# Filler matmuls on the tensor engine at the start of the front, expert and attention stages

A Trainium2 kernel in raw Bass, reviewed for correctness before it was run.

## The reference

~~~python
import numpy as np
import jax
import jax.numpy as jnp
def _softmax(x, axis=-1):
    return jax.nn.softmax(x, axis=axis)
def _gelu(x):
    return jax.nn.gelu(x, approximate=True)
def _silu(x):
    return jax.nn.silu(x)
def _sigmoid(x):
    return jax.nn.sigmoid(x)
def _layernorm(x, axis=-1, eps=1e-05):
    m = jnp.mean(x, axis=axis, keepdims=True)
    v = jnp.var(x, axis=axis, keepdims=True)
    return (x - m) / jnp.sqrt(v + eps)
def _scatter_add(tgt, idx, src, axis=0):
    return tgt.at[idx].add(src)
def _segment_sum(src, seg, n):
    return jax.ops.segment_sum(src, seg, n)
kernel_name = 'mk_prb_d1_jaxref_r4_b30741'
def setup_inputs(seed: int=0):
    np.random.seed(seed)
    _w = jnp.asarray
    def _L0_attn_setup():
        import jax, jax.numpy as jnp
        import numpy as np
        import math
        D_MODEL = 256
        NUM_HEADS = 16
        def alibi_slopes(num_heads):
            x = (2 ** 8) ** (1.0 / num_heads)
            return jnp.array([1.0 / x ** (i + 1) for i in range(num_heads)], dtype=jnp.float32)
        key = jax.random.key(seed)
        k1, k2 = jax.random.split(key)
        x = jax.random.normal(k1, (4, 512, D_MODEL), dtype=jnp.float32)
        W_kqv = jax.random.normal(k2, (3 * D_MODEL, D_MODEL), dtype=jnp.float32) * (1.0 / math.sqrt(D_MODEL))
        return {'x': x, 'W_kqv': W_kqv}
    _L0_attn_in = _L0_attn_setup()
    def _L0_ffn_setup():
        import jax, jax.numpy as jnp
        import numpy as np
        B, S, D = (1, 512, 256)
        E, K, F = (8, 2, 352)
        NS = 2
        SCALE = 2.5
        def _swiglu_mlp(x, wg, wu, wd):
            return jax.nn.silu(x @ wg) * (x @ wu) @ wd
        key = jax.random.key(seed)
        ks = jax.random.split(key, 8)
        s = 0.02
        return {'hidden_states': jax.random.normal(ks[0], (B, S, D), jnp.float32), 'gate_w': jax.random.normal(ks[1], (E, D), jnp.float32) * s, 'w_gate': jax.random.normal(ks[2], (E, D, F), jnp.float32) * s, 'w_up': jax.random.normal(ks[3], (E, D, F), jnp.float32) * s, 'w_down': jax.random.normal(ks[4], (E, F, D), jnp.float32) * s, 'sw_gate': jax.random.normal(ks[5], (D, F * NS), jnp.float32) * s, 'sw_up': jax.random.normal(ks[6], (D, F * NS), jnp.float32) * s, 'sw_down': jax.random.normal(ks[7], (F * NS, D), jnp.float32) * s}
    _L0_ffn_in = _L0_ffn_setup()
    _d = {'L0_attn_x': _L0_attn_in['x'], 'L0_attn_W_kqv': _L0_attn_in['W_kqv'], 'L0_ffn_gate_w': _L0_ffn_in['gate_w'], 'L0_ffn_w_gate': _L0_ffn_in['w_gate'], 'L0_ffn_w_up': _L0_ffn_in['w_up'], 'L0_ffn_w_down': _L0_ffn_in['w_down'], 'L0_ffn_sw_gate': _L0_ffn_in['sw_gate'], 'L0_ffn_sw_up': _L0_ffn_in['sw_up'], 'L0_ffn_sw_down': _L0_ffn_in['sw_down']}
    _x0 = _d['L0_attn_x']
    _d['L0_attn_x'] = jax.random.normal(jax.random.fold_in(jax.random.key(seed), 1), (8, 1024, 256), dtype=_x0.dtype)
    del _x0
    return _d
def reference(L0_attn_x, L0_attn_W_kqv, L0_ffn_gate_w, L0_ffn_w_gate, L0_ffn_w_up, L0_ffn_w_down, L0_ffn_sw_gate, L0_ffn_sw_up, L0_ffn_sw_down):
    def _L0_attn_ref(x, W_kqv):
        import jax, jax.numpy as jnp
        import numpy as np
        import math
        D_MODEL = 256
        NUM_HEADS = 16
        def alibi_slopes(num_heads):
            x = (2 ** 8) ** (1.0 / num_heads)
            return jnp.array([1.0 / x ** (i + 1) for i in range(num_heads)], dtype=jnp.float32)
        B, S, D = x.shape
        H = NUM_HEADS
        hd = D // H
        scale = math.sqrt(D)
        kqv = x @ W_kqv.T
        k_, q_, v_ = jnp.split(kqv, 3, axis=-1)
        q = q_.reshape(B, S, H, hd).transpose(0, 2, 1, 3)
        k = k_.reshape(B, S, H, hd).transpose(0, 2, 1, 3)
        v = v_.reshape(B, S, H, hd).transpose(0, 2, 1, 3)
        pos = jnp.arange(S)
        rel = pos[None, :] - pos[:, None]
        bias = alibi_slopes(H)[:, None, None] * rel.astype(jnp.float32)
        score = jnp.einsum('bhsd,bhnd->bhsn', q, k) / scale + bias[None]
        attn = jax.nn.softmax(score, axis=-1)
        out = jnp.einsum('bhsn,bhnd->bhsd', attn, v)
        return out.transpose(0, 2, 1, 3).reshape(B, S, D)
    def _L0_ffn_ref(hidden_states, gate_w, w_gate, w_up, w_down, sw_gate, sw_up, sw_down):
        import jax, jax.numpy as jnp
        import numpy as np
        B, S, D = (1, 512, 256)
        E, K, F = (8, 2, 352)
        NS = 2
        SCALE = 2.5
        def _swiglu_mlp(x, wg, wu, wd):
            return jax.nn.silu(x @ wg) * (x @ wu) @ wd
        identity = hidden_states
        x = hidden_states.reshape(-1, hidden_states.shape[-1])
        T = x.shape[0]
        logits = x.astype(jnp.float32) @ gate_w.astype(jnp.float32).T
        scores = jax.nn.softmax(logits, axis=-1)
        topk_w, topk_i = jax.lax.top_k(scores, K)
        topk_w = topk_w / (topk_w.sum(-1, keepdims=True) + 1e-20) * SCALE
        combine = jnp.zeros((T, E), jnp.float32).at[jnp.arange(T)[:, None], topk_i].set(topk_w)
        g = jax.nn.silu(jnp.einsum('td,edf->etf', x, w_gate)) * jnp.einsum('td,edf->etf', x, w_up)
        expert_out = jnp.einsum('etf,efd->etd', g, w_down)
        y = jnp.einsum('te,etd->td', combine, expert_out).astype(x.dtype)
        y = y.reshape(identity.shape)
        return y + _swiglu_mlp(identity, sw_gate, sw_up, sw_down)
    x = L0_attn_x
    xn = _layernorm(x, axis=-1)
    x = x + _L0_attn_ref(xn, L0_attn_W_kqv) + _L0_ffn_ref(xn, L0_ffn_gate_w, L0_ffn_w_gate, L0_ffn_w_up, L0_ffn_w_down, L0_ffn_sw_gate, L0_ffn_sw_up, L0_ffn_sw_down)
    return x
_drawn_inputs = setup_inputs
def setup_inputs(seed=0):
    import zlib
    import numpy as np
    out = dict(_drawn_inputs(seed))
    spreads = {}
    factors = {}
    for name, (base, spread) in spreads.items():
        noise = np.random.default_rng([zlib.crc32(name.encode()), seed]).standard_normal(out[name].shape)
        drawn = base * np.exp(spread * noise) if base else spread * noise
        out[name] = jnp.asarray(drawn.astype(out[name].dtype))
    for name, factor in factors.items():
        out[name] = (out[name] * factor).astype(out[name].dtype)
    return out
~~~

## The kernel before

This version passed the check below.

Parts that the change does not touch are left out, as marked.

~~~python
from contextlib import ExitStack
import numpy as np
import concourse.bass as bass
from concourse import mybir
F32 = mybir.dt.float32
F32R = mybir.dt.float32r
I32 = mybir.dt.int32
ALU = mybir.AluOpType
ACT = mybir.ActivationFunctionType
AX = mybir.AxisListType
ds = bass.ds
P = 128
B, S, D = 8, 1024, 256
T = B * S
H, HD = 16, 16
E, F = 8, 352
NS = 2
EA = E + NS
KD = D // P
FC = [128, 128, 96]
NBLK = T // P
TT = 512
TB = TT // P
NT = T // TT
MOE_TILES = 2 * T // P + E
EPS = 1e-5
ROUTE_SCALE = 2.5
GU = 2 * F
DN = len(FC) * D
GROUPS = B * H // 4
GH = 4
HQ = S // 2
NK = S // P
VW = 32
# ... lines 35 to 57 left out
def build(nc, x, wqkv, gate_wt, w_gate, w_up, w_down, sw_gate, sw_up, sw_down, ident_in, tri_in, ali, out):
    with ExitStack() as kernel_ctx:
        def dram(name, shape, dt=F32):
            return nc.dram_tensor(name, shape, dt, kind="Internal").ap()
# ... lines 62 to 71 left out
        def sb(name, shape, dt=F32):
            return kernel_ctx.enter_context(nc.sbuf_tensor(name, shape, dt))
        keep = dict(
            ctx=kernel_ctx,
            ident=sb("ident", [P, P]),
            logits=sb("logits", [P, NBLK * E]),
            pick=sb("pick", [P, 2, NBLK]),
# ... lines 79 to 83 left out
        with ExitStack() as early_ctx:
            def sb(name, shape, dt=F32):
                return early_ctx.enter_context(nc.sbuf_tensor(name, shape, dt))
            keep.update(
                raw_gu=sb("wgu_lo", [P, KD * E * GU], F32R),
                raw_dn=sb("wdn_lo", [P, E * DN], F32R),
                raw_in=kernel_ctx.enter_context(nc.semaphore("raw_in")),
# ... lines 91 to 113 left out
def stage(nc, ctx, keep):
    def sb(name, shape, dt=F32):
        return ctx.enter_context(nc.sbuf_tensor(name, shape, dt))
    def ps(name, shape, dt=F32):
        return ctx.enter_context(nc.psum_tensor(name, shape, dt))
    def sem(name):
        return keep["ctx"].enter_context(nc.semaphore(name))
    return sb, ps, sem
def front(nc, keep, scratch, x, wqkv, gate_wt, sw_gate, sw_up, sw_down, w_gate, w_up, w_down, ident_in, tri_in, ali):
    with ExitStack() as ctx:
        sb, ps, sem = stage(nc, ctx, keep)
        ident, logits, pick, slot, count, em8 = (keep[k] for k in ("ident", "logits", "pick", "slot", "count", "em8"))
        raw_gu, raw_dn = keep["raw_gu"], keep["raw_dn"]
        FS = NS * F
        SC = FS // P + 1
        SL = FS - (SC - 1) * P
        UP0 = FS + SL
        DT = TB * E
        w_hi, w_lo = (sb(n, [P, KD, 3 * D + E], F32R) for n in ("w_hi", "w_lo"))
        s_gu = [sb(f"s_gu_{h}", [P, KD, 2 * FS], F32R) for h in ("hi", "lo")]
        s_dn = [sb(f"s_dn_{h}", [P, SC, D], F32R) for h in ("hi", "lo")]
        tri, ones = sb("tri", [P, P]), sb("ones", [P, P])
        x_sb, qk_out, v_out = keep["x_sb"], keep["qk_out"], keep["v_out"]
        tile_no, w_off_i, blk_i, back = (keep[k] for k in ("tile_no", "w_off_i", "blk_i", "back"))
# ... lines 138 to 145 left out
        HR = 3
# ... lines 147 to 162 left out
        p_u = ps("p_u", [P, 4, TT])
        p_y = ps("p_y", [P, TB, D])
        names = ("w_in const_in ali_st init zero_st x_in0 x_in1 x_in2 x_in3 ve_ready pow_ready xn_ok xn_st xt_ps xt_hi_ok "
                 "xt_lo_ok w_hi_ok w_lo_ok s_in s_hi_ok s_lo_ok u_ps u_act u_dve qk_hi_ok qk_st0 qk_st1 qk_st2 qk_st3 "
                 "logit_ok v_st gated_ok h_hi_ok h_lo_ok dn_ps base_ok base_st0 base_st1 base_st2 base_st3 both_ok slot_ok scat0 scat1 "
                 "dve_c passed")
        s = {n: sem("a_" + n) for n in names.split()}
        raw_in = keep["raw_in"]
        INIT = 10
        KINDS = ["qk"] * 4 + ["v"] * 4 + ["g", "u"] * 3 + ["r"] + ["g", "u"] * 2 + ["m"]
        READ_LAST = {"qk": "dve", "v": "act", "g": "act", "u": "dve", "r": "dve", "m": "dve"}
        NU = len(KINDS)
        FIRST_U = {"qk": 0, "v": 4, "r": 14}
        G_AT, U_AT = (8, 10, 12, 15, 17, 19), (9, 11, 13, 16, 18, 19)
# ... lines 177 to 186 left out
        def _(sp):
# ... lines 188 to 201 left out
            load_x(0)
            sp.dma_start(ident[:], ident_in).then_inc(s["const_in"], 16)
            sp.dma_start(tri[:], tri_in).then_inc(s["const_in"], 16)
            load_x(1)
# ... lines 206 to 235 left out
        def _(pool):
            g = nc.gpsimd
            g.memset(zeros, 0).then_inc(s["init"], 1)
            pool.wait_ge(s["init"], 1)
            g.dma_start(scratch["lists"].rearrange("(p n) o -> p (n o)", p=P), zeros).then_inc(s["zero_st"], 16)
            g.memset(half[:], -0.5).then_inc(s["init"], 1)
            g.memset(ones[:], 1.0).then_inc(s["init"], 1)
            g.memset(v_out[:], 1.0).then_inc(s["init"], 1)
            g.iota(em8[:], [[1, E]], base=-E, channel_multiplier=0,
                   allow_small_or_imprecise_dtypes=True).then_inc(s["init"], 1)
            for r in (region, region0):
                g.iota(r[:], [[T, E]], base=0, channel_multiplier=0,
                       allow_small_or_imprecise_dtypes=True).then_inc(s["init"], 1)
            g.iota(token[:], [[P, NBLK]], base=0, channel_multiplier=1).then_inc(s["init"], 1)
            g.memset(one8[:], 1.0).then_inc(s["init"], 1)
            g.iota(tile_no[:], [[1, MOE_TILES]], base=0, channel_multiplier=0,
                   allow_small_or_imprecise_dtypes=True).then_inc(s["init"], 1)
            pool.wait_ge(s["init"], INIT)
            def power(n):
                pool.wait_ge(s["ve_ready"], n + 1)
# ... lines 256 to 269 left out
        def _(dve):
# ... lines 271 to 305 left out
            def finish(n):
                dve.wait_ge(s["dn_ps"], SC * (n + 1))
                xb = x_sb[n % 4]
                v.tensor_tensor(xb[:], p_y[:], xb[:], ALU.add).then_inc(s["base_ok"], 1)
            def gate(n, ch):
                j = n * SC + ch
# ... lines 312 to 386 left out
            moments(0)
            dve.wait_ge(s["init"], INIT)
            c.link(v.memset(carry[:], 1.0))
            c.link(v.memset(carry[:, :, 0:1], 0.0))
# ... lines 391 to 421 left out
        def _(act):
# ... lines 423 to 470 left out
            a.copy(s_dn[0][:], d32).then_inc(s["s_hi_ok"], 1)
            act.wait_ge(s["init"], INIT)
            for n in range(NT):
                for ch in range(4):
                    split_qk(n, ch)
                if n:
                    act.wait_ge(s["v_st"], 16 * n)
                for b in range(TB):
                    copy_v(n, b)
                for ch in range(SC):
                    silu(n, ch)
                    split_h(n, ch)
                    if ch == 1 and n + 1 < NT:
                        split_x(n + 1)
        @block.tensor
        def _(pe):
            t = nc.tensor
            def bank(use):
                if use >= 4:
                    name, value = read_by(use - 4)
                    pe.wait_ge(s[name], value)
                return p_u[:, use % 4]
            def turn_x(n):
                pe.wait_ge(s["xn_ok"], n + 1)
                if n:
                    pe.wait_ge(s["xt_lo_ok"], n)
                for b in range(TB):
                    for k in range(KD):
                        last = t.transpose(p_xt[:, k, b * P:(b + 1) * P], xn[:, b, k * P:(k + 1) * P], ident[:])
                last.then_inc(s["xt_ps"], 1)
            def products(dst, lhs, rhs):
                n = 0
                for k in range(KD):
                    for a, b in ((0, 0), (0, 1), (1, 0)):
                        last = t.matmul(dst, lhs[a](k), rhs[b](k), start=(n == 0), stop=(n == 3 * KD - 1))
                        n += 1
                return last
            def by_weights(n, use, ws, c0):
                xs = (xt_hi[n % 2], xt_lo[n % 2])
                products(bank(use), [lambda k, w=w: w[:, k, c0:c0 + P] for w in ws],
                         [lambda k, w=w: w[:, k] for w in xs]).then_inc(s["u_ps"], 1)
            def values(n, b):
                xs = (xt_hi[n % 2], xt_lo[n % 2])
                products(bank(n * NU + FIRST_U["v"] + b)[:, 0:D + E],
                         [lambda k, w=w: w[:, k, b * P:(b + 1) * P] for w in xs],
                         [lambda k, w=w: w[:, k, 2 * D:] for w in (w_hi, w_lo)]).then_inc(s["u_ps"], 1)
            def hidden(n, ch):
                if ch == SC - 1:
                    by_weights(n, n * NU + G_AT[ch], s_gu, ch * P)
                else:
                    by_weights(n, n * NU + G_AT[ch], s_gu, ch * P)
                    by_weights(n, n * NU + U_AT[ch], s_gu, UP0 + ch * P)
            def down(n, ch):
                j = n * SC + ch
                pe.wait_ge(s["h_lo_ok"], j + 1)
                if ch == 0 and n:
                    pe.wait_ge(s["base_ok"], n)
                rows = slice(SL, P) if ch == SC - 1 else slice(0, P)
                for b in range(TB):
                    cols = slice(b * P, (b + 1) * P)
                    for i, (hh, dd) in enumerate(((h_hi, 0), (h_hi, 1), (h_lo, 0))):
                        last = t.matmul(p_y[:, b], hh[j % HR][rows, cols], s_dn[dd][rows, ch],
                                        start=(ch == 0 and i == 0 and b % 2 == 0), stop=(ch == SC - 1 and i == 2),
                                        skip_group_check=True)
                last.then_inc(s["dn_ps"], 1)
            def route(n):
                pe.wait_ge(s["both_ok"], n + 1)
                dst = bank(n * NU + FIRST_U["r"])
                mine = both[:].rearrange("p e b -> p (e b)")
                t.matmul(dst[:, 0:DT], tri[:], mine, start=True, stop=True)
                t.matmul(dst[:, DT:2 * DT], ones[:], mine, start=True, stop=True).then_inc(s["u_ps"], 1)
            pe.wait_ge(s["const_in"], 32)
            turn_x(0)
            pe.wait_ge(s["w_lo_ok"], 1)
            for n in range(NT):
                pe.wait_ge(s["xt_lo_ok"], n + 1)
                for ch in range(4):
                    by_weights(n, n * NU + ch, (w_hi, w_lo), ch * P)
                    if n and ch % 2:
                        down(n - 1, SC - 2 + ch // 2)
                for b in range(TB):
                    values(n, b)
                if n == 0:
                    pe.wait_ge(s["s_lo_ok"], 2)
                    pe.wait_ge(s["init"], INIT)
                for ch in range(SC):
                    hidden(n, ch)
                    if ch == 1 and n + 1 < NT:
                        turn_x(n + 1)
                    if ch >= 2:
                        down(n, ch - 2)
                    if ch == 2:
                        route(n)
            for ch in (SC - 2, SC - 1):
                down(NT - 1, ch)
def experts(nc, keep, scratch):
    with ExitStack() as ctx:
        sb, ps, sem = stage(nc, ctx, keep)
        ident = keep["ident"]
        wgu = [sb("wgu_hi", [P, KD * E * GU], F32R), keep["raw_gu"]]
        wdn = [sb("wdn_hi", [P, E * DN], F32R), keep["raw_dn"]]
        XB = 4
        x_sb = [sb(f"xe{i}", [P, D]) for i in range(XB)]
        ids = [sb(f"ids{i}", [P, 1], I32) for i in range(XB)]
        xt = [[sb(f"xet_{h}{i}", [P, KD, P], F32R) for i in range(2)] for h in ("hi", "lo")]
        gated, h_sb = sb("gated", [P, F]), sb("h_sb", [P, F])
        ht = [[sb(f"ht_{h}{i}", [P, 3, P], F32R) for i in range(2)] for h in ("hi", "lo")]
        y_sb = [sb(f"y{i}", [P, D]) for i in range(XB)]
        w_off_i, blk_i = keep["w_off_i"], keep["blk_i"]
        p_x = ps("pe_x", [P, KD, P])
        p_gate, p_up = ps("p_gate", [P, 512]), ps("p_up", [P, 512])
        p_h, p_y = ps("pe_h", [P, 3, P]), ps("pe_y", [P, 512])
        names = "passed split_hi split"
        s = {n: sem("e_" + n) for n in names.split()}
        block = ctx.enter_context(nc.Block())
        def stream(name, more):
            ns = (more + " x_in0 x_in1 x_in2 x_in3 xt_ps xt_hi xt_lo gate_ps up_ps gated h_ok "
                  "ht_ps ht_hi ht_lo y_ps y_free y_st0 y_st1 y_st2 y_st3")
            return {n: sem(f"{name}_{n}") for n in ns.split()}
        rt = stream("rt", "id_in0 id_in1 id_in2 id_in3")
        def io(eng, q, n, src, dst, ids_of=None, residual=None):
            def load(j, u, free):
                if free is not None:
                    eng.wait_ge(q["xt_ps"], free)
                if ids_of is None:
                    eng.dma_start(x_sb[u][:], src[ds(j * P, P)]).then_inc(q[f"x_in{u}"], 16)
                else:
                    blk = eng.value_load(ids_of[0:1, ds(j, 1)], min_val=0, max_val=E * T // P - 1)
                    eng.dma_start(ids[u][:], src[ds(blk * P, P)]).then_inc(q[f"id_in{u}"], 16)
            for i in range(XB):
                eng.sem_inc(q[f"y_st{i}"], 16)
            for j in range(XB - 1):
                load(j, j, None)
            def load_residual(j, u, turn):
                eng.wait_ge(q[f"y_st{u}"], 16 * (turn + 1))
                eng.dma_start(y_sb[u][:], residual[ds(j * P, P)]).then_inc(q[f"r_in{u}"], 16)
            if residual is not None:
                load_residual(0, 0, 0)
                load_residual(1, 1, 0)
# ... lines 610 to 636 left out
        def pe_stream(pe, q, n, subs, gu, dn, gu_off, dn_off):
            t = nc.tensor
            n_exp = NS if subs == NS else E
            def turn_x(j, u, turn):
                pe.wait_ge(q[f"x_in{u}"], 16 * (turn + 1))
                for k in range(KD):
                    last = t.transpose(p_x[:, k], x_sb[u][:, k * P:(k + 1) * P], ident[:])
                last.then_inc(q["xt_ps"], 1)
            def project_up(j, u, off, up):
# ... lines 646 to 653 left out
            def turn_h(job):
                pe.wait_ge(q["h_ok"], job + 1)
                for c, rows in enumerate(FC):
                    ins = t.transpose(p_h[0:rows, c], h_sb[:, c * P:c * P + rows], ident[:])
                ins.then_inc(q["ht_ps"], 1)
            def down(j, sub, par, off):
# ... lines 660 to 663 left out
                for c, rows in enumerate(FC):
                    for a, b in ((0, 0), (0, 1), (1, 0)):
                        last = t.matmul(p_y[:, 0:D], ht[a][par][0:rows, c], dn[b][0:rows, ds(off + c * D, D)],
                                        start=(i == 0 and sub == 0), stop=(i == all_ - 1 and sub == subs - 1))
                        i += 1
# ... lines 669 to 707 left out
                    act.wait_ge(q["gate_ps"], job + 1)
                    a.activation(gated[:], p_gate[:, 0:F], ACT.Silu).then_inc(q["gated"], 1)
                    if sub == 0 and not last:
                        split_x(j + 1, 1 - par)
                    act.wait_ge(q["ht_ps"], job + 1)
                    jp = job_parity(subs, par, sub)
                    a.copy(ht[0][jp][:, 0:2], p_h[:, 0:2])
                    a.copy(ht[0][jp][0:FC[2], 2], p_h[0:FC[2], 2]).then_inc(q["ht_hi"], 1)
            steps(act, n, XB, step)
        def dve_stream(dve, q, n, subs):
            v = nc.vector
            def split_x(j, par):
                dve.wait_ge(q["xt_hi"], j + 1)
                v.tensor_tensor(xt[1][par][:], p_x[:], xt[0][par][:].bitcast(F32), ALU.subtract).then_inc(q["xt_lo"], 1)
            def finish(j, u, turn):
                dve.wait_ge(q["y_ps"], j + 1)
                if subs == NS:
                    dve.wait_ge(q[f"r_in{u}"], 16 * (turn + 1))
                    v.tensor_tensor(y_sb[u][:], p_y[:, 0:D], y_sb[u][:], ALU.add).then_inc(q["y_free"], 1)
                else:
                    dve.wait_ge(q[f"y_st{u}"], 16 * (turn + 1))
                    v.tensor_copy(y_sb[u][:], p_y[:, 0:D]).then_inc(q["y_free"], 1)
            dve.sem_inc(q["y_free"], 1)
            def step(j, u, turn, first, last):
                par = u % 2
                if first:
                    split_x(0, 0)
                for sub in range(subs):
                    job = subs * j + sub
                    if sub == 0 and not last:
                        split_x(j + 1, 1 - par)
                    dve.wait_ge(q["gated"], job + 1)
                    dve.wait_ge(q["up_ps"], job + 1)
                    v.tensor_tensor(h_sb[:], p_up[:, 0:F], gated[:], ALU.mult).then_inc(q["h_ok"], 1)
                    if sub == 0 and not first:
                        finish(j - 1, (u - 1) % XB, turn - (1 if u == 0 else 0))
                    dve.wait_ge(q["ht_hi"], job + 1)
                    jp = job_parity(subs, par, sub)
                    v.tensor_tensor(ht[1][jp][:, 0:2], p_h[:, 0:2], ht[0][jp][:, 0:2].bitcast(F32), ALU.subtract)
                    v.tensor_tensor(ht[1][jp][0:FC[2], 2], p_h[0:FC[2], 2], ht[0][jp][0:FC[2], 2].bitcast(F32),
                                    ALU.subtract).then_inc(q["ht_lo"], 1)
                if last:
                    finish(j, u, turn)
            steps(dve, n, XB, step)
        @block.sync
        def _(sp):
            for sem_, value in keep["landed"]["lists"]:
                sp.wait_ge(sem_, value)
            io(sp, rt, MOE_TILES, scratch["lists"], scratch["yr"], blk_i)
        @block.vector
        def _(dve):
            v = nc.vector
            for e in range(E):
                dve.wait_ge(s["split_hi"], 3 * e + 3)
                for hi, lo in zip(expert_parts(wgu[0], wdn[0], e), expert_parts(wgu[1], wdn[1], e)):
                    v.tensor_tensor(lo, lo.bitcast(F32), hi.bitcast(F32), ALU.subtract).then_inc(s["split"], 1)
            dve_stream(dve, rt, MOE_TILES, 1)
        @block.scalar
        def _(act):
            a = nc.scalar
            act.wait_ge(keep["raw_in"], 64 * E)
            for e in range(E):
                for hi, lo in zip(expert_parts(wgu[0], wdn[0], e), expert_parts(wgu[1], wdn[1], e)):
                    a.copy(hi, lo.bitcast(F32)).then_inc(s["split_hi"], 1)
            act_stream(act, rt, MOE_TILES, 1)
        @block.tensor
        def _(pe):
            pe.wait_ge(s["split"], 3 * E)
            def offset(row, most):
                return lambda pe, j, sub: pe.value_load(w_off_i[0:1, row, ds(j, 1)], min_val=0, max_val=most)
            pe_stream(pe, rt, MOE_TILES, 1, wgu, wdn, offset(0, (E - 1) * GU), offset(1, (E - 1) * DN))
def attend(nc, keep, scratch, out):
    with ExitStack() as ctx:
        sb, ps, sem = stage(nc, ctx, keep)
        ident, logits, pick, slot, em8 = (keep[k] for k in ("ident", "logits", "pick", "slot", "em8"))
        NB_OP = 3
        PAIRS = GH // 2
        k_op = [sb(f"k_op{i}", [P, PAIRS, S], F32R) for i in range(NB_OP)]
        q_op = [sb(f"q_op{i}", [P, PAIRS, S], F32R) for i in range(NB_OP)]
        v_op = [sb(f"v_op{i}", [P, NK, GH * VW]) for i in range(NB_OP)]
        probs = [sb(f"probs{i}", [P, GH, HQ]) for i in range(4)]
        part = [sb(f"part{i}", [P, 2, 2, 4]) for i in range(2)]
        neg = [sb(f"neg{i}", [P, 8 * PAIRS], F32R) for i in range(2)]
        m_row = [sb(f"m_row{i}", [8 * PAIRS, P], F32R) for i in range(2)]
        o_sb = [sb(f"o_sb{i}", [P, HQ]) for i in range(2)]
        o_t = [sb(f"o_t{i}", [P, 4, GH, HD + 1]) for i in range(2)]
        rec = [sb(f"rec{i}", [P, 4, GH]) for i in range(2)]
        att = sb("att", [P, 2 * NK, D])
        base_c = [sb(f"base_c{i}", [P, D]) for i in range(2)]
        y_c = [[sb(f"y_c{k}{i}", [P, D]) for i in range(2)] for k in range(2)]
        fin = sb("fin", [P, 3, NK, D])
        slot_i = sb("yslot_i", [P, 2, NBLK], I32)
        wts = sb("wts", [P, 2, NBLK])
        of_e = sb("of_e", [P, 2, NBLK])
        ex, cmp_ = (fin[:, 0, 2 * i:2 * i + 2].rearrange("p q d -> p (q d)").rearrange("p (n e) -> p n e", e=E)
                    for i in range(2))
        t64, z64 = sb("t64", [P, NBLK]), sb("z64", [P, NBLK])
        p1 = [ps(f"p1_{i}", [P, 2, 512]) for i in range(2)]
        p2 = [ps(f"p2_{i}", [P, 512]) for i in range(3)]
        p_o = ps("p_o", [P, HQ])
        names = ("passed ones_in init s1_ps s1_read neg_ok s2_ps s2_read pv_done o_ok rec_ok sub_ok "
                 "ex_ok w_ready dve_w pool_r pool_c o_st0 o_st1 att_ok o_out base_in0 base_in1 yg_in0 yg_in1 fin_base fin_y "
                 "dve_f fin_ok fin_st")
        s = {n: sem("t_" + n) for n in names.split()}
        k_in = [sem(f"t_k_in{u}") for u in range(NB_OP)]
        v_in = [sem(f"t_v_in{u}") for u in range(NB_OP)]
        m_in = [sem(f"t_m_in{h}") for h in range(2)]
        UNITS = 2 * NK * GH
        HALF = UNITS // 2
        MAX_UNITS = UNITS // 2
        CHUNK = 8
        CHUNKS = MAX_UNITS // CHUNK
        TURN_AT = HALF + 5
        OWN_TURN = 5
        OUT_COPY, OUT_TURN, OUT_SEEN = 3, 13, 11
        SIDE = HQ // 2
        R1 = MAX_UNITS
        K_LOAD = 14
        def ring1(g):
            return (g + 1) * R1
        def turns_at(g):
            out = [OWN_TURN] + [h * HALF + OUT_TURN for h in range(2) if g or h]
            return sorted(out + ([TURN_AT] if g < GROUPS - 1 else []))
        def use2(g, n):
            before = 1 + sum(UNITS + len(turns_at(i)) for i in range(g))
            return before + n + sum(t < n for t in turns_at(g))
        def groups(eng, emit):
            turns = (GROUPS - 2) // 3
            assert turns * 3 == GROUPS - 2
            emit(0, 0, 0, False, True)
            for g in range(1, GROUPS - 1):
                emit(g, g % 3, g // 3, True, True)
            emit(GROUPS - 1, (GROUPS - 1) % 3, (GROUPS - 1) // 3, True, False)
        def following(u, turn):
            return (u + 1) % 3, turn + (1 if u == 2 else 0)
        block = ctx.enter_context(nc.Block())
        @block.sync
        def _(sp):
# ... lines 846 to 848 left out
            for i in range(NB_OP):
                sp.wait_ge(s["init"], NB_OP)
                for x in range(2):
                    row = 64 * x + S2_ROWS - 1
                    sp.dma_start(k_op[i][row:row + 1].bitcast(F32),
                                 ali[H:H + 1, 0:1].to_broadcast([1, PAIRS, S])).then_inc(s["ones_in"], 16)
            def load(g, u):
                b, hg = g // (H // GH), g % (H // GH)
                for base, op, parts in ((0, k_op, ((0, 0), (HD, 0), (2 * HD + 2, 1))),
                                        (D, q_op, ((0, 0), (HD, 1), (2 * HD + 2, 0)))):
                    for row, hl in parts:
                        src = (qk[hl][ds(hg * (GH * HD) + base, GH * HD), ds(b * S, S)]
                               .rearrange("(p x d) t -> x d p t", p=PAIRS, x=2))
                        for x in range(2):
                            r = 64 * x + row
                            sp.dma_start(op[u][r:r + HD].bitcast(F32), src[x]).then_inc(k_in[u], 16)
                al = ali[ds(hg * GH, GH)].rearrange("(p x) a t -> x a p t", x=2)
                for x in range(2):
                    r = 64 * x + 2 * HD
                    sp.dma_start(k_op[u][r:r + 2].bitcast(F32), al[x]).then_inc(k_in[u], 16)
                sp.dma_start(v_op[u][:], scratch["v"][ds(b * S, S), ds(hg * (GH * VW), GH * VW)]
                             .rearrange("(k p) c -> p k c", p=P)).then_inc(v_in[u], 16)
# ... lines 871 to 890 left out
            for i in range(NB_OP):
                n_loads = len([g for g in range(GROUPS) if g % 3 == i])
                sp.wait_ge(k_in[i], n_loads * 16 * K_LOAD)
                sp.wait_ge(v_in[i], n_loads * 16)
            for half in range(2):
# ... lines 896 to 902 left out
        def _(pool):
            g_ = nc.gpsimd
            for i in range(NB_OP):
                for x in range(2):
                    r = 64 * x + 32
                    g_.memset(q_op[i][r:r + 32].bitcast(F32), 1.0)
                pool.drain().then_inc(s["init"], 1)
            rows = Chain(pool, s["pool_r"])
            for e in range(E):
# ... lines 912 to 964 left out
        def _(dve):
# ... lines 966 to 988 left out
            def max_unit(use, w):
# ... lines 990 to 992 left out
                v.tensor_reduce(part[c_ % 2][:, kh, :, qb], p1[use % 2][:], AX.X, ALU.max,
                                negate=True).then_inc(s["s1_read"], 1)
            def join(c_, done):
                dve.wait_ge(s["s1_read"], done)
# ... lines 997 to 1061 left out
        def _(act):
# ... lines 1063 to 1077 left out
                    act.wait_ge(s["att_ok"], x_no - 1)
                ot = p2[use % 3][:].rearrange("p (q h c) -> p q h c", q=4, h=GH)
                a.copy(o_t[x_no % 2][:], ot[:, :, :, 0:HD + 1]).then_inc(s["s2_read"], 1)
                act.wait_ge(s["s2_read"], use + 4)
                act.sem_inc(s["o_out"], 1)
            def output_copy(g, half):
                act.wait_ge(s["pv_done"], (g * 2 + half) * NK + 2 * NK)
                a.copy(o_sb[half][:], p_o[:]).then_inc(s["o_ok"], 1)
            row_copy(0, 0, 0)
            def group(g, u, turn, has_prev, has_next):
                for n in range(UNITS):
                    half, kb, h = n // HALF, n % HALF // GH, n % GH
                    use = use2(g, n)
                    act.wait_ge(s["s2_ps"], use + 1)
                    if h == 0:
                        act.wait_ge(s["pv_done"], g * (2 * NK) + (half * NK + kb - 3 + NK))
                    a.activation(probs[kb % 4][:, h], p2[use % 3][:], ACT.Exp).then_inc(s["s2_read"], 1)
                    if n == OWN_TURN:
                        row_copy(g, use + 1, 1)
                    elif n == TURN_AT and has_next:
                        row_copy(g + 1, use + 1, 0)
                    elif n % HALF == OUT_TURN and (half or has_prev):
                        turned_copy(*((g, 0) if half else (g - 1, 1)), use + 1)
                    if n % HALF == OUT_COPY and (n >= HALF or has_prev):
                        output_copy(*((g, 0) if n >= HALF else (g - 1, 1)))
                if not has_next:
                    output_copy(g, 1)
            groups(act, group)
        @block.tensor
        def _(pe):
            t = nc.tensor
            def max_half(u, use, w, x):
                c, r = divmod(w, CHUNK)
                half, pair = divmod(c, PAIRS)
                qb, kh = divmod(r, 2)
                q0 = (4 * half + qb) * P
                lo = 64 * x
                return t.matmul(p1[use % 2][:, x], q_op[u][lo:lo + S1_ROWS, pair, q0:q0 + P],
                                k_op[u][lo:lo + S1_ROWS, pair, kh * 512:(kh + 1) * 512], start=True, stop=True)
            def turn_max(g, half, use):
                pe.wait_ge(s["neg_ok"], g * CHUNKS + PAIRS * (half + 1))
                pe.wait_ge(s["s2_read"], use + 1)
                t.transpose(p2[use % 3][0:8 * PAIRS, 0:P], neg[half][:].bitcast(F32), ident[:]).then_inc(s["s2_ps"], 1)
            def score(u, use, n):
                half, kb, h = n // HALF, n % HALF // GH, n % GH
                pair, x = divmod(h, 2)
                lo = 64 * x
                t.matmul(p2[use % 3][:], k_op[u][lo:lo + S2_ROWS, pair, kb * P:(kb + 1) * P],
                         q_op[u][lo:lo + S2_ROWS, pair, half * HQ:(half + 1) * HQ],
                         start=True, stop=True).then_inc(s["s2_ps"], 1)
            def products(g, u, half, kb, side):
                if kb == 0 and side == 0:
                    pe.wait_ge(s["o_ok"], g * 2 + (half + 1))
                cols = slice(side * SIDE, (side + 1) * SIDE)
                for h in range(GH):
                    ins = t.matmul(p_o[32 * h:32 * h + 32, cols], v_op[u][:, kb, VW * h:VW * h + VW],
                                   probs[kb % 4][:, h, cols], start=(kb == 0 and side == 0), stop=(kb == NK - 1),
                                   skip_group_check=True)
                if side:
                    ins.then_inc(s["pv_done"], 1)
            def turn_output(g, half, use):
                pe.wait_ge(s["o_ok"], g * 2 + (half + 2))
                pe.wait_ge(s["s2_read"], use + 1)
                for q in range(4):
                    ins = t.transpose(p2[use % 3][:, q * P:(q + 1) * P], o_sb[half][:, q * P:(q + 1) * P], ident[:])
                ins.then_inc(s["s2_ps"], 1)
            pe.wait_ge(s["ones_in"], 16 * 2 * NB_OP)
            pe.wait_ge(k_in[0], 16 * K_LOAD)
            pe.wait_ge(s["init"], NB_OP)
            for w in range(MAX_UNITS):
                pe.wait_ge(s["s1_read"], w + 1)
                max_half(0, w, w, 1)
                max_half(0, w, w, 0).then_inc(s["s1_ps"], 1)
                if w == MAX_UNITS // 2 + 2:
                    turn_max(0, 0, 0)
            def group(g, u, turn, has_prev, has_next):
                nu, nt = following(u, turn)
                read = lambda n: use2(g, n) + 4
                for n in range(UNITS):
                    half, l = divmod(n, HALF)
                    if has_next and n == 0:
                        pe.wait_ge(k_in[nu], (nt + 1) * (16 * K_LOAD))
                    if l == 0:
                        pe.wait_ge(m_in[half], (g + 1) * (32 * PAIRS))
                    if n == 0:
                        pe.wait_ge(v_in[u], (turn + 1) * 16)
                    use, use1 = use2(g, n), ring1(g) + n // 2
                    pe.wait_ge(s["s2_read"], use + 1)
                    if has_next and n % 2 == 0:
                        pe.wait_ge(s["s1_read"], use1 + 1)
                    score(u, use, n)
                    if has_next:
                        ins = max_half(nu, use1, n // 2, 1 - n % 2)
                        if n % 2:
                            ins.then_inc(s["s1_ps"], 1)
                        if n == TURN_AT:
                            turn_max(g + 1, 0, use + 1)
                    if n == OWN_TURN:
                        turn_max(g, 1, use + 1)
                    if l % 2 and (n > GH or has_prev):
                        side = l % GH // 2
                        k_ago = n // GH - 1
                        pe.wait_ge(s["s2_read"], use2(g, 0) + 3 if k_ago < 0 else read(GH * k_ago + GH - 1))
                        if k_ago < 0:
                            products(g - 1, (u + 2) % 3, 1, NK - 1, side)
                        else:
                            products(g, u, k_ago // NK, k_ago % NK, side)
                    if l == OUT_TURN and (half or has_prev):
                        turn_output(*((g, 0) if half else (g - 1, 1)), use + 1)
                if not has_next:
                    pe.wait_ge(s["s2_read"], read(UNITS - 1))
                    for side in range(2):
                        products(g, u, 1, NK - 1, side)
                    turn_output(g, 1, use2(g, UNITS))
            groups(pe, group)
def kernel(L0_attn_x, L0_attn_W_kqv, L0_ffn_gate_w, L0_ffn_w_gate, L0_ffn_w_up, L0_ffn_w_down,
           L0_ffn_sw_gate, L0_ffn_sw_up, L0_ffn_sw_down):
    import concourse.bacc as bacc
    from concourse.bass_utils import run_bass_kernel_spmd
    f32 = np.float32
    ratio = (2 ** 8) ** (1.0 / H)
    slopes = np.array([1.0 / ratio ** (i + 1) for i in range(H)], dtype=f32)
    bias = slopes[:, None] * (np.arange(S) - (S - 1)).astype(f32)[None, :]
    top = (bias.view(np.uint32) & np.uint32(0xFFFFF000)).view(f32)
    ali = np.zeros((H + 1, 2, S), f32)
    ali[:H, 0], ali[:H, 1], ali[H] = top, bias - top, 1.0
    arrays = {
        "x": np.ascontiguousarray(L0_attn_x).reshape(T, D),
        "wqkv": np.ascontiguousarray(np.asarray(L0_attn_W_kqv).T),
        "gate_wt": np.ascontiguousarray(np.asarray(L0_ffn_gate_w).T),
        "w_gate": np.ascontiguousarray(L0_ffn_w_gate),
        "w_up": np.ascontiguousarray(L0_ffn_w_up),
        "w_down": np.ascontiguousarray(L0_ffn_w_down),
        "sw_gate": np.ascontiguousarray(L0_ffn_sw_gate),
        "sw_up": np.ascontiguousarray(L0_ffn_sw_up),
        "sw_down": np.ascontiguousarray(L0_ffn_sw_down),
        "ident": np.eye(P, dtype=f32),
        "tri": np.triu(np.ones((P, P), f32), 1),
        "ali": ali,
    }
    nc = bacc.Bacc("TRN2", target_bir_lowering=False, num_devices=1)
    args = [nc.dram_tensor(f"in_{k}", a.shape, mybir.dt.from_np(a.dtype), kind="ExternalInput").ap()
            for k, a in arrays.items()]
    out = nc.dram_tensor("out_0", (T, D), F32, kind="ExternalOutput").ap()
# ... lines 1222 to 1225 left out
~~~

## The change

The tensor engine's clock is halved when it has been idle, and each of the three stages starts with the engine waiting for loads or for weight splits. The change fills those waits with small fp32 matmuls on constant tiles, so that the array is warm when the real products start. Results go to PSUM regions that the first real accumulation group in them overwrites with `start=True`. In the expert and attention stages the single long wait becomes a series of shorter waits with filler between them, and the attention prologue gets two filler matmuls per unit.

~~~diff
--- before.py
+++ after.py
@@ -538,8 +538,11 @@
                 dst = bank(n * NU + FIRST_U["r"])
                 mine = both[:].rearrange("p e b -> p (e b)")
                 t.matmul(dst[:, 0:DT], tri[:], mine, start=True, stop=True)
                 t.matmul(dst[:, DT:2 * DT], ones[:], mine, start=True, stop=True).then_inc(s["u_ps"], 1)
+            pe.wait_ge(s["init"], INIT)
+            for _ in range(30):
+                t.matmul(p_y[:, 0, 0:P], ones[:], ones[:], start=True, stop=True)
             pe.wait_ge(s["const_in"], 32)
             turn_x(0)
             pe.wait_ge(s["w_lo_ok"], 1)
             for n in range(NT):
@@ -771,9 +774,12 @@
                     a.copy(hi, lo.bitcast(F32)).then_inc(s["split_hi"], 1)
             act_stream(act, rt, MOE_TILES, 1)
         @block.tensor
         def _(pe):
-            pe.wait_ge(s["split"], 3 * E)
+            for e in range(E):
+                pe.wait_ge(s["split"], 3 * e + 3)
+                for _ in range(9):
+                    nc.tensor.matmul(p_y[:, 0:P], ident[:], ident[:], start=True, stop=True)
             def offset(row, most):
                 return lambda pe, j, sub: pe.value_load(w_off_i[0:1, row, ds(j, 1)], min_val=0, max_val=most)
             pe_stream(pe, rt, MOE_TILES, 1, wgu, wdn, offset(0, (E - 1) * GU), offset(1, (E - 1) * DN))
 def attend(nc, keep, scratch, out):
@@ -1141,14 +1147,20 @@
                 for q in range(4):
                     ins = t.transpose(p2[use % 3][:, q * P:(q + 1) * P], o_sb[half][:, q * P:(q + 1) * P], ident[:])
                 ins.then_inc(s["s2_ps"], 1)
             pe.wait_ge(s["ones_in"], 16 * 2 * NB_OP)
-            pe.wait_ge(k_in[0], 16 * K_LOAD)
             pe.wait_ge(s["init"], NB_OP)
+            def idle(n):
+                for _ in range(n):
+                    t.matmul(p_o[:, 0:P], ident[:], ident[:], start=True, stop=True)
+            for m in range(1, K_LOAD + 1):
+                pe.wait_ge(k_in[0], 16 * m)
+                idle(5)
             for w in range(MAX_UNITS):
                 pe.wait_ge(s["s1_read"], w + 1)
                 max_half(0, w, w, 1)
                 max_half(0, w, w, 0).then_inc(s["s1_ps"], 1)
+                idle(2)
                 if w == MAX_UNITS // 2 + 2:
                     turn_max(0, 0, 0)
             def group(g, u, turn, has_prev, has_next):
                 nu, nt = following(u, turn)
~~~

## The check

The check is the build for the chip, then a run in the instruction-level simulator with its race detector on. The run must end, and the outputs must be finite and agree with the reference within bounds. The ways it can end:

A. it passes
B. a data race: two accesses to the same memory (SBUF, PSUM or DRAM) that nothing orders, a PSUM bank conflict among them
C. a semaphore race: a wait that different increments can meet, or an increment or clear that is not ordered with a wait and can change what the wait sees
D. deadlock or hang: instructions wait on each other for ever, whether the build finds the cycle, the simulator stops, or the run times out
E. NaN or inf turns up in an output or on the way
F. wrong values: finite, but they differ from the reference by more than the check allows
G. a read of memory that was never written or still holds another tile's data, or an access out of bounds
H. the build refuses the kernel: no space, an operand or instruction that the hardware rules do not allow, or a check of the builder such as low-precision accumulation
I. the chip stops the program with an error

## The review, before the run

**Attention prologue, semaphore `k_in[0]` (least trust).** The old code had one wait, `pe.wait_ge(k_in[0], 16 * K_LOAD)`, at 224. The new code waits at every step: `for m in range(1, K_LOAD + 1): pe.wait_ge(k_in[0], 16 * m)`.

The increments come from `load(0, 0)` on the sync engine:
- The k rows take 3 parts x 2 and the q rows take 3 parts x 2.
- The two `ali` rows bring the total to 14 DMAs, each with `.then_inc(k_in[u], 16)`.
- No wait is visible between the DMAs inside `load`, so all 14 can be in flight together.

The Trainium skill's page "DMA: Bandwidth & Descriptors" says that completion is not FIFO per issuing engine. It adds that a transfer's 16 is made up of separate engine completions, so two DMAs on one semaphore can fill each other's count. The wait at 16 may therefore be met by the first DMA, by a later one, or by pieces of several. Only m = 14 has a single meaning, because 224 is the whole sum. The thirteen waits from 16 to 208 are each a wait that different increments can meet.

No data depends on those thirteen waits. `idle(5)` reads only `ident` and writes `p_o`, and the first `max_half` comes after 224. Values and data ordering therefore hold. A detector that requires each wait to have a determined set of increments still objects.

The rest of the kernel is consistent with that rule. It has `x_in0..3`, `qk_st0..3`, `base_st0..3`, `y_st0..3` and one `k_in` and `v_in` per buffer. Groups of DMAs on one semaphore are awaited in the shown code only at full sums: `const_in` at 32, `ones_in` at 96, `raw_in` at 64 * E, `m_in` at 64 per group.

**Expert stage, `split`.** The DVE alone increments it, three times per expert, in program order. Waits at 3, 6, ..., 24 are unambiguous, and the last equals the old wait.

**Expert stage, PSUM.** The filler writes `p_y[:, 0:P]`. The first wait at 3 follows DVE work, which itself waits on `split_hi` from ACT. Both engines have thus left the front stage before any bank is reused. `down` starts with `start=(i == 0 and sub == 0)`, which clears the bank. DVE reads only after `y_ps`.

**Front, `init`.** The Pool increments are zeros, half, ones, v_out, em8, two regions, token, one8 and tile_no, which make 10 = INIT. None of them waits on PE, so the earlier PE wait adds no cycle. `ones` is written before it is read.

**Front, `p_y`.** It is [128, 4, 256] fp32, which is two banks. The filler touches 128 columns of the first. `down` uses `start` at ch 0 for b 0 and b 2, once per bank, so the filler value of 128 is discarded. `finish` reads after `dn_ps`, which comes from later matmuls on the same in-order engine.

**Attention, `p_o`.** One bank. All filler is issued before group 0, so no accumulation group is open. `products` uses `start` at kb 0, side 0 in each of the four quadrants. That clears the written bits across the bank, including the filler's columns 0 to 127. Side 1 then overwrites. `output_copy` waits on `pv_done`, after all real products.

**Counts elsewhere.** Filler has no `then_inc`, so `s1_ps`, `s2_ps`, `pv_done` and `u_ps` keep their totals. The MAX_UNITS loop keeps its `s1_read` waits. Moving the `init` wait before the `k_in` waits adds no cycle, because the sync engine, up to `load(0, 0)`, depends on Pool and not on PE.

**Operands and numerics.** `ones` and `ident` are [128, 128] fp32 in SBUF and outputs are 128 fp32 columns inside one bank. All results are finite. Back-to-back writes to the same PSUM columns come from one in-order engine.

Every suspicion closes except the intermediate waits on `k_in[0]`.

A 0.21, B 0.04, C 0.70, D 0.01, E 0.005, F 0.01, G 0.01, H 0.01, I 0.005

Forecast: C.

## The result

The version failed with a semaphore race.

~~~text
SemaphoreRace: PE (I-19178) waits for semaphore $204 t_k_in0 >= 16, which can be met by SP (I-9081) (incremented it to 16) and also by SP (I-9087) (incremented it to 112): on hardware the wait may pass after either.
~~~

## The repair

A later version passed the same check. Against the failing version:

~~~diff
--- before.py
+++ after.py
@@ -1146,21 +1146,20 @@
                 pe.wait_ge(s["s2_read"], use + 1)
                 for q in range(4):
                     ins = t.transpose(p2[use % 3][:, q * P:(q + 1) * P], o_sb[half][:, q * P:(q + 1) * P], ident[:])
                 ins.then_inc(s["s2_ps"], 1)
             pe.wait_ge(s["ones_in"], 16 * 2 * NB_OP)
             pe.wait_ge(s["init"], NB_OP)
             def idle(n):
                 for _ in range(n):
                     t.matmul(p_o[:, 0:P], ident[:], ident[:], start=True, stop=True)
-            for m in range(1, K_LOAD + 1):
-                pe.wait_ge(k_in[0], 16 * m)
-                idle(5)
+            idle(130)
+            pe.wait_ge(k_in[0], 16 * K_LOAD)
             for w in range(MAX_UNITS):
                 pe.wait_ge(s["s1_read"], w + 1)
                 max_half(0, w, w, 1)
                 max_half(0, w, w, 0).then_inc(s["s1_ps"], 1)
                 idle(2)
                 if w == MAX_UNITS // 2 + 2:
                     turn_max(0, 0, 0)
             def group(g, u, turn, has_prev, has_next):
                 nu, nt = following(u, turn)
~~~

## Why

The fault is the ladder of waits in the tensor engine's prologue of `attend`:

`for m in range(1, K_LOAD + 1):`
`pe.wait_ge(k_in[0], 16 * m)`
`idle(5)`

The increments come from `load(g, u)` on the sync engine. For one group it issues three parts of two DMAs into `k_op`, three parts of two into `q_op`, and two more for the `ali` rows. That is 6 + 6 + 2 = 14 = `K_LOAD`. Each ends in `.then_inc(k_in[u], 16)`, and `load` shows no wait between them.

All fourteen can therefore be in flight at once, and nothing orders their completions. The total of 224 has one meaning: every DMA of the set has landed. A smaller value does not say which DMAs have landed.

The tool reports the first rung. Among the waits shown on `k_in[0]`, only m = 1 asks for 16, and the message names `t_k_in0 >= 16`. In the simulated order I-9081 raised the count to 16 and I-9087 raised it to 112. Since 112 = 7 x 16, I-9087 made the seventh increment. With no order between the two, I-9087 could have come first and met the wait alone. Hence "on hardware the wait may pass after either".

The rungs from 32 to 208 have the same form. The message names none of them, so that they would be refused too is not run.

In the repair, one exchange matters. The three ladder lines go, and `pe.wait_ge(k_in[0], 16 * K_LOAD)` returns. This is the wait of the version before the change, which passed. It removes the cause, because no wait on a partial sum of these DMAs remains.

It does not repair any data ordering, because none was broken. The ladder's last rung, m = 14, was already a wait for 224. The filler between rungs reads only `ident` and writes only `p_o`.

`idle(130)` does not affect the race. It replaces 14 x 5 = 70 filler matmuls paced by the loads with 130 that run without regard to them.

The rest of the change stayed in place and passed:
- the 30 fillers in `front` behind `pe.wait_ge(s["init"], INIT)`;
- `idle(2)` in the `MAX_UNITS` loop;
- the stepped wait `pe.wait_ge(s["split"], 3 * e + 3)` in `experts`.

The last is the useful contrast. It is also a ladder, but every increment of `split` comes from the vector engine's own instructions in program order. Each of its values is reached in only one way.

The evidence does not settle why the tool paired the first increment with the seventh rather than with another. It does not show whether the 130 fillers cover the load time. No timing is shown for either version.

## On a chip

No wrong values are to be expected: the operands are still guarded by the last rung at 224, and this stage's filler touches only `ident` and columns of `p_o` that `products` later starts afresh. Only the moment at which filler runs would vary, since by the Trainium skill's "DMA: Bandwidth & Descriptors" engine completions of several DMAs in flight can together fill a shared count. This rests on that page and on the code; no chip run is shown.

## The review in hindsight

The review named the failing wait and the right letter. The deciding step was to count the 14 DMAs of `load(0, 0)` on `k_in[0]`, see no wait between them, and conclude that "Only m = 14 has a single meaning, because 224 is the whole sum."

It also separated two questions that are easily merged: whether data depends on the thirteen early waits, which it does not, and whether those waits have a determined set of increments, which they lack. Finding the data safe did not lead it to a pass.

Its clearance of the `split` ladder, "in program order", held: the repaired version keeps that ladder and passed. The same holds for the filler in `front`, the writes to both `p_y` tiles, and the `p_o` filler, all of which remain in the passing version.

No real flaw shows.

## What to carry to other kernels

When one wait for a full sum is split into smaller steps, ask who makes the increments. The steps on `split` kept single meanings because one compute engine makes every increment, in program order; where several DMAs in flight together share the semaphore and nothing orders their completions, no sum that counts only some of them has a fixed meaning. A wait used only for pacing is judged by the same rule, even if no data depends on it. Pace filler by a fixed count ahead of the full wait, as the repair does; a semaphore for each DMA would also give single meanings, but that was not run here.
